# A change to a kernel

A Trainium2 kernel in Tile for eight cores. Each change is traced through the code before it is run; then its result is given, and at the end why.

## The inputs

From the reference program:

~~~python
kernel_name = 'mk_conv_preact_d2_conv_nchw128_9fb589'
~~~

The reference program's inputs, by name, type and shape, before any split over the cores:

~~~text
x: bfloat16 [16, 128, 48, 48]
L0_conv_p5_w: bfloat16 [1, 128, 48, 48]
L0_conv_w6: bfloat16 [128, 128]
L0_conv_w8: bfloat16 [64, 1, 1, 5]
L0_conv_w10: bfloat16 [128, 192]
L1_conv_dw_w: bfloat16 [128, 1, 7, 7]
L1_conv_dw_b: bfloat16 [128]
L1_conv_ln_g: bfloat16 [128]
L1_conv_ln_b: bfloat16 [128]
L1_conv_w1: bfloat16 [512, 128]
L1_conv_b1: bfloat16 [512]
L1_conv_w2: bfloat16 [128, 512]
L1_conv_b2: bfloat16 [128]
L1_conv_ls: bfloat16 [128]
~~~

## The kernel

This version passes the check below. Parts that the changes do not touch are left out, as marked.

~~~python
import contextlib
import ml_dtypes
import numpy as np
import concourse.tile as tile
from concourse import mybir, bass
from concourse.libnrt import PhysicalAddress, get_dma_mask_from_physical, logical_to_physical_core_id
BF = mybir.dt.bfloat16
F32 = mybir.dt.float32
I32 = mybir.dt.int32
ACT = mybir.ActivationFunctionType
OP = mybir.AluOpType
AX = mybir.AxisListType
ENG = mybir.EngineType
EPS = 1e-5
NPX = 2304
def input_shard_spec():
    return {"x": (("core_a", "core_b", "hbm"), None, None, None)}
def const_tables():
# ... lines 19 to 22 left out
    for ci in range(2):
        for px in range(64):
            t[2 * (63 - px) + ci, 256 + 64 * ci + px] = 1.0
    for ci in range(2):
        t[ci, 384:512] = (p % 2 == ci)
    for ci in range(2):
        t[2 * np.arange(64) + ci, 512 + 64 * ci + np.arange(64)] = 1.0
# ... lines 30 to 34 left out
        m[:, 128 * j:128 * j + 128] = ok.reshape(18, 128)
    return t.astype(ml_dtypes.bfloat16), g, m.astype(ml_dtypes.bfloat16)
def dap(t, offset, dims):
    a = t[:]
    return bass.AP(a.tensor, a.offset + offset, [list(d) for d in dims])
class Plan:
    LAT = 0.15
# ... lines 42 to 61 stand in the diff
    def order(self):
        self._ranks()
        left, ready_at = {}, {}
        for o in self.ops:
            if o["make"]:
                left[o["make"]] = left.get(o["make"], 0) + 1
        for o in self.ops:
# ... lines 69 to 73 left out
        todo, out = list(self.ops), []
        while todo:
            able = []
            for o in todo:
                if any(left[t] for t in o["need"]):
                    continue
                start = max([eng_free.get(o["eng"], 0.0)] + [ready_at[t] for t in o["need"]])
                if o["alloc"]:
                    busy = holds[o["alloc"][0]]
                    if len(busy) >= self.slots[o["alloc"][0]]:
                        ends = [e for _, e in busy if e is not None]
# ... lines 85 to 91 left out
            o = max((o for o in able if o["eng"] == first["eng"] and o["start"] <= first["start"] + self.LOOK),
                    key=lambda o: (o["rank"], -o["n"]))
            todo.remove(o)
            start = o["start"]
            end = start + o["dur"]
            eng_free[o["eng"]] = end
            if o["alloc"]:
                tag, key = o["alloc"]
# ... lines 100 to 105 left out
            if o["dma"] is not None:
                d0 = max(end + 0.9, dma_free)
                dma_free = d0 + o["dma"]
                done = dma_free + 1.1
            if o["free"]:
                for h in holds[where[o["free"]]]:
                    if h[0] == o["free"]:
                        h[1] = done
            if o["make"]:
                t = o["make"]
                left[t] -= 1
                ready_at[t] = max(ready_at.get(t, 0.0), done)
            out.append((start, len(out), o))
        out.sort(key=lambda e: e[:2])
        return [o for _, _, o in out]
def kernel(tc, ins, outs):
    nc = tc.nc
    x_in, out = ins["x"], outs[0]
    V, S, G, T = nc.vector, nc.scalar, nc.gpsimd, nc.tensor
    with tc.tile_pool(name="w", bufs=1) as wp, \
         tc.tile_pool(name="sb", bufs=1) as sp, \
         tc.tile_pool(name="st", bufs=2) as st, \
         tc.tile_pool(name="dr", bufs=1, space=bass.MemoryType.DRAM) as dp, \
         tc.tile_pool(name="ps2", bufs=2, space=bass.MemoryType.PSUM) as ps2, \
         tc.tile_pool(name="ps1", bufs=2, space=bass.MemoryType.PSUM) as ps1:
        plan = Plan({"big": 2, "a": 2, "b": 2})
        op = plan.op
        PS = {}
        def psum(tag, key, shape, dtype=F32):
            pool = ps2 if tag == "big" else ps1
            PS[key] = pool.tile(shape, dtype, name=key, tag=tag)
            return PS[key]
        ctab, gtab, mtab = const_tables()
        ctab, gtab, mtab = (nc.inline_tensor(t, name=n) for t, n in ((ctab, "ctab"), (gtab, "gtab"), (mtab, "mtab")))
        x = [wp.tile([128, NPX], BF, name=f"x{s}") for s in range(2)]
        dwt = wp.tile([128, 49], BF, name="dwt")
        cst = wp.tile([128, 640], BF, name="cst")
        gm4 = wp.tile([128, 128], F32, name="gm4")
        msk = wp.tile([18, 5, 128], BF, name="msk")
        w10 = wp.tile([128, 192], BF, name="w10")
        w8 = wp.tile([64, 5], BF, name="w8")
        w6 = wp.tile([128, 128], BF, name="w6")
        p5 = wp.tile([128, NPX], BF, name="p5")
        w1 = wp.tile([128, 4, 128], BF, name="w1")
        w2 = wp.tile([128, 512], BF, name="w2")
# ... lines 151 to 158 stand in the diff
        zrow = wp.tile([11, 208], BF, name="zrow")
        w10T = wp.tile([64, 384], BF, name="w10T")
        w6n = wp.tile([128, 128], BF, name="w6n")
        w8p = wp.tile([64, 3, 15], BF, name="w8p")
        wc = wp.tile([15, 128], BF, name="wc")
        w1T = wp.tile([128, 512], BF, name="w1T")
        w2T = wp.tile([128, 4, 128], BF, name="w2T")
        b1f = wp.tile([128, 4], F32, name="b1f")
        b2f = wp.tile([128, 1], F32, name="b2f")
        vecf = wp.tile([128, 6], F32, name="vecf")
        w1g = wp.tile([128, 4, 128], F32, name="w1g")
        w1c = wp.tile([128, 4, 128], BF, name="w1c")
        w2s = wp.tile([128, 512], BF, name="w2s")
        rs = wp.tile([128, 8], F32, name="rs")
        recv0 = wp.tile([128, 3, 7, 768], BF, name="recv0")
        d0 = dp.tile([2, 32, 8, 96], BF, name="d0")
        d2 = dp.tile([2, 8, 2, 32, 256], BF, name="d2")
        LP = NPX + 208
        P = dp.tile([10 * LP + 208], BF, name="timg")
        ident, pair = cst[:, 0:128], cst[:, 128:256]
        sel = [cst[:, 256:320], cst[:, 320:384]]
        par = cst[:, 384:512]
        csel = [cst[:, 512:576], cst[:, 576:640]]
# ... lines 182 to 190 stand in the diff
        load("ACT", cst[:], ctab[:, :], 0.5, "cst", -9)
        load("ACT", gm4[:], gtab[:, :], 0.2, "gm4", -8)
        load("ACT", w8[:], ins["L0_conv_w8"].rearrange("o a b c -> o (a b c)"), 0.03, "w8", -7)
        load("SP", w10[:], ins["L0_conv_w10"][:, :], 0.27, "w10", -8)
        load("SP", w6[:], ins["L0_conv_w6"][:, :], 0.18, "w6", -8)
# ... lines 196 to 240 stand in the diff
        load("SP", lnrow[:, 0, :], dap(ins["L1_conv_ln_g"], 0, [[0, 128], [1, 128]]), 0.2, "lnrow", 300)
        load("SP", lnrow[:, 1, :], dap(ins["L1_conv_ln_b"], 0, [[0, 128], [1, 128]]), 0.2, "lnrow", 300)
# ... lines 243 to 249 stand in the diff
            for k in range(3):
                T.transpose(pw[0:64, 128 * k:128 * k + 128], w10[:, k::3], ident)
            T.transpose(pw[:, 384:512], w6[:], ident)
        def pw_copy():
            S.activation(out=w10T[:], in_=PS["pw"][0:64, 0:384], func=ACT.Copy)
            S.activation(out=w6n[:], in_=PS["pw"][:, 384:512], func=ACT.Copy, scale=-1.0)
        def w8_copy():
            for k in range(3):
                V.tensor_copy(out=w8p[:, k, 5 * k:5 * k + 5], in_=w8[:])
        def pc_mm():
            pc = psum("b", "pc", [128, 128])
            for k in range(3):
                T.matmul(pc[0:15, :], lhsT=w8p[:, k, :], rhs=w10T[:, 128 * k:128 * k + 128], start=(k == 0), stop=(k == 2))
# ... lines 263 to 315 stand in the diff
                pg = psum("ab"[s], key, [128, 8])
                T.matmul(pg[:, 0:1 + k], lhsT=gm4[:], rhs=sv()[:, 0:1 + k], start=True, stop=True)
            def var():
                pg = PS[key]
                gs = st.tile([128, 2], F32, name="gs")
                nv = st.tile([128, 1], F32, name="nv")
                V.tensor_copy(out=gs[:, 0:1], in_=pg[:, 0:1])
                V.tensor_reduce(out=gs[:, 1:2], in_=pg[:, 1:1 + k], axis=AX.X, op=OP.add)
                V.scalar_tensor_tensor(out=nv[:], in0=gs[:, 0:1], scalar=gs[:, 0:1], in1=gs[:, 1:2], op0=OP.mult, op1=OP.subtract)
                V.tensor_scalar(out=nv[:], in0=nv[:], scalar1=-1.0, scalar2=0.0, op0=OP.mult, op1=OP.max)
# ... lines 326 to 351 stand in the diff
            ab = "ab"[s]
            sc = str(s)
            def stat_tiles():
                d["sv"] = st.tile([128, 3], F32, name="sv", tag=f"sv{s}")
                d["sv2"] = st.tile([128, 6], F32, name="sv2", tag=f"sv2{s}")
                d["xm"] = sp.tile([128, 2, NPX], BF, name=f"xm{s}", tag=f"s1{s}")
                d["xnT"] = sp.tile([128, 18, 128], BF, name=f"xnT{s}", tag=f"s2{s}")
                d["t6"] = sp.tile([128, 18, 128], BF, name=f"t6{s}", tag=f"s4{s}")
                d["mt"] = sp.tile([128, 128], BF, name=f"mt{s}", tag=f"mt{s}")
                d["mxn"] = st.tile([128, 1], BF, name="mxn", tag=f"mxn{s}")
                d["t1m"] = st.tile([128, 18], BF, name="t1m", tag=f"t1m{s}")
            stat_tiles()
            xn, mn = d["xm"][:, 0], d["xm"][:, 1]
            sv, sv2, xnT, t6, mt, mxn, t1m = (d[k] for k in ("sv", "sv2", "xnT", "t6", "mt", "mxn", "t1m"))
            if s == 0:
# ... lines 367 to 398 stand in the diff
                    pt = psum(ab, key, [128, 6, 128], BF)
                    for j in range(6):
                        T.transpose(pt[:, j, :], patch(xn, 6 * i + j), ident)
                def maxes(i=i):
                    m64 = sp.tile([128, 6, 64], BF, name="m64", tag=f"m64{i % 2}")
                    m32 = sp.tile([128, 6, 32], BF, name="m32", tag=f"m32{i % 2}")
                    c = slice(6 * i, 6 * i + 6)
# ... lines 406 to 415 stand in the diff
            def t1_mask():
                d["t1T"] = sp.tile([18, 5, 128], BF, name="t1T", tag="t1T")
                V.tensor_tensor(out=d["t1T"][:], in0=PS[f"pm{s}"][0:18, :].rearrange("p (o q) -> p o q", o=1).to_broadcast([18, 5, 128]),
                                in1=msk[:], op=OP.mult)
            po = 5 * s * LP + 208
# ... lines 421 to 440 stand in the diff
                def mm(k=k, n=n, key=key):
# ... lines 442 to 450 stand in the diff
                def mm(k=k, n=n, key=key):
                    p11 = psum(ab, key, [128, 4, 128])
                    for i in range(n):
                        T.matmul(p11[:, i, :], lhsT=patch(d["t1s"], k + i), rhs=wc[:], start=True, stop=True)
                def acc(k=k, n=n):
# ... lines 456 to 468 stand in the diff
                n = min(512, NPX - k)
# ... lines 470 to 497 stand in the diff
                    if hb == 0:
                        d["xT"] = sp.tile([128, 7, 7, 64], BF, name=f"xT{s}", tag=f"s4{s}")
                    px_ = psum(ab, key, [128, 7, 64])
                    for wb in range(7):
                        for ci in range(2):
# ... lines 503 to 515 stand in the diff
                def mm(g0=g0, n=n, key=key):
                    xT = d["xT"]
                    if g0 == 0:
                        d["yy"] = sp.tile([128, 2, 36, 64], BF, name=f"yy{s}", tag=f"s1{s}")
                    py = psum(ab, key, [128, 12, 36])
                    T.matmul(py[:, 0:n, :], lhsT=par, rhs=dwb2[:, g0:g0 + n].rearrange("p (g o) -> p g o", o=1).to_broadcast([128, n, 36]),
                             start=True, stop=False)
                    for g in range(g0, g0 + n):
                        gb, gs = g // 2, g % 2
                        for qw in range(2):
                            for qh in range(2):
                                o = 256 * qh + gs
                                T.matmul(py[:, g - g0, :], lhsT=tw[:, 32 * qw + gb, o:o + 255:2],
# ... lines 529 to 543 stand in the diff
                ms = st.tile([128, 2, 36], F32, name="ms")
# ... lines 545 to 574 stand in the diff
                        if hb == 0:
                            d["z"] = sp.tile([128, 48, 48], BF, name=f"z{s}", tag=f"s2{s}")
                        pz = psum(ab, key, [128, 8, 48])
                        for wb in range(6):
# ... lines 579 to 587 stand in the diff
                    key = f"ph{s}{p}{j}"
                    def mm(p=p, j=j, key=key):
                        ph = psum("big", key, [128, 2, 512])
                        for i in range(2):
                            T.matmul(ph[:, i, 0:384], lhsT=w1T[:, 128 * j:128 * j + 128],
                                     rhs=d["z"][:, 16 * p + 8 * i:16 * p + 8 * i + 8, :], start=True, stop=True)
                    def gelu(p=p, j=j, key=key):
                        if j == 0:
                            d["h"] = sp.tile([128, 4, 2, 384], BF, name="h", tag=f"h{(3 * s + p) % 2}")
# ... lines 597 to 604 stand in the diff
                        po_ = psum(ab, key, [128, 384])
                        for j in range(4):
                            T.matmul(po_[:], lhsT=w2T[:, j, :], rhs=d[f"h{p}"][:, j, i, :], start=(j == 0), stop=(j == 3))
# ... lines 608 to 619 stand in the diff
            recv1 = wp.tile([128, 3, 7, 768], BF, name="recv1", tag="tw")
            cur["stack"] = contextlib.ExitStack()
            cur["cc"] = cur["stack"].enter_context(
                tc.collective(replica_groups=[list(range(8))], shared_outs=[recv1[:]], sems=3, stream="second"))
            cur["recv"] = recv1
        def send(s, p):
            cc, recv = cur["cc"], cur["recv"]
            mine = x[s][:, 768 * p:768 * p + 768]
            for arm in tc.SwitchCoreId([ENG.Pool, ENG.SP], n=128):
                rank = arm.logical % 8
                base = arm.logical - rank
                if rank != 0:
# ... lines 632 to 634 left out
                    cc.remote_dma(recv[:, p, rank - 1, :], mine, remote_sem=cc.sems[p], pid=pa.pnc,
# ... lines 636 to 653 left out
        with tc.manual_schedule():
            for o in plan.order():
                o["fn"]()
        cur["stack"].close()
~~~

## The check

Each version is built for the chip and then run in the instruction-level simulator with its race detector on. The run must end, and the outputs must be finite and agree with the reference within bounds. A version can fail by a data race, a semaphore race, a deadlock, NaN or inf, wrong values, a read of memory that it has not written, or a refusal by the build. The simulator fills memory that was never written with NaN and refuses most reads of bytes that still belong to an earlier tile. Tile gives a tile its slot at its first write; tiles of one tag take their slots in the order in which the code first writes them, while other ready work may be reordered; a deadlock over slots is found when the kernel is built. The race detector takes semaphore waits and drains, with what follows from them, as order. Queue order serves between TensorE's matmuls and transposes, except in the row-tile case below; on another engine it does not order a compute instruction's write after an earlier compute instruction's read, whatever the distance. It also counts as data races, when nothing orders them, two engines on one PSUM bank and 32-partition quadrant, reads included; two matmuls from different row tiles of one tiling mode into one bank and quadrant; and two Pool instructions in which different Q7 cores both read or both write the same 16 partitions, the cores being counted from each operand's start partition. A wait on an engine's compute instruction covers its earlier compute instructions. Most reads of SBUF or PSUM bytes last written under another tensor's name are refused, padding included.

## Change 1, to the kernel above

~~~diff
--- before.py
+++ after.py
@@ -42,20 +42,27 @@
     LOOK = 0.15
     def __init__(self, slots):
         self.ops, self.slots = [], slots
-    def op(self, eng, dur, fn, need=(), make=None, alloc=None, free=None, prio=0, dma=None, tail=0.0):
+    def op(self, eng, dur, fn, need=(), make=None, alloc=None, free=None, prio=0, dma=None, tail=0.0, chain=None):
         need = (need,) if isinstance(need, str) else tuple(need)
         self.ops.append(dict(eng=eng, dur=dur, fn=fn, need=need, make=make, alloc=alloc, free=free,
-                             prio=prio, dma=dma, n=len(self.ops), tail=tail))
+                             dma=dma, n=len(self.ops), tail=tail, chain=chain or (eng, make)))
     def _ranks(self):
         users = {}
         for o in self.ops:
             for t in o["need"]:
                 users.setdefault(t, []).append(o)
+        last = {}
+        for o in reversed(self.ops):
+            o["next"] = last.get(o["chain"])
+            last[o["chain"]] = o
         def rank(o):
             if "rank" not in o:
                 cost = o["dur"] + self.LAT + (2.0 + o["dma"] if o["dma"] is not None else 0.0)
                 after = [rank(u) for u in users.get(o["make"], ())]
                 o["rank"] = cost + max([o["tail"]] + after)
+                if o["next"]:
+                    step = o["dur"] if o["dma"] is None else max(o["dur"], o["dma"])
+                    o["rank"] = max(o["rank"], step + rank(o["next"]))
             return o["rank"]
         for o in self.ops:
             rank(o)
@@ -151,8 +158,8 @@
         lnrow = wp.tile([128, 2, 128], BF, name="lnrow")
         vec = wp.tile([128, 6], BF, name="vec")
         dwb2 = wp.tile([128, 64], BF, name="dwb2")
+        epst = wp.tile([128, 1], F32, name="epst")
         warm = wp.tile([128, 1], F32, name="warm")
-        epst = wp.tile([128, 1], F32, name="epst")
         drow = [sp.tile([8, 32, 24, 2, 2], BF, name=f"drow{ci}", tag=f"h{ci}") for ci in range(2)]
         tw = wp.tile([128, 64, 512], BF, name="tw", tag="tw")
         xp = [wp.tile([128, 7, 56, 8], BF, name=f"xp{s}") for s in range(2)]
@@ -182,9 +189,10 @@
         xf = [x_in[s].rearrange("c h w -> c (h w)") for s in range(2)]
         def load(eng, o, i, cost, make, prio=0):
             q = {"SP": nc.sync, "ACT": S}[eng]
-            op(eng, 0.6, lambda: q.dma_start(out=o, in_=i), make=make, prio=prio, dma=cost)
-        op("DVE", 0.05, lambda: V.memset(epst[:], EPS), make="eps", prio=-9)
-        op("ACT", 1.4, lambda: S.activation(out=warm[:], in_=epst[:], func=ACT.Sqrt), need="eps", make="warm", prio=-5)
+            op(eng, 0.6, lambda: q.dma_start(out=o, in_=i), make=make, dma=cost)
+        op("DVE", 0.05, lambda: V.memset(epst[:], EPS), make="eps", tail=200)
+        op("ACT", 1.4, lambda: S.activation(out=warm[:], in_=epst[:], func=ACT.Sqrt), need="eps", make="warm", tail=150)
+        op("ACT", 1.4, lambda: S.activation(out=warm[:], in_=warm[:], func=ACT.Gelu_apprx_tanh), need=("gn10", "gn11", "sv20"), make="gel")
         for h in range(2):
             load("SP", x[0][:, 1152 * h:1152 * h + 1152], xf[0][:, 1152 * h:1152 * h + 1152], 0.87, f"x0{h}", -9)
         load("ACT", dwt[:], ins["L1_conv_dw_w"].rearrange("c o a b -> c (o a b)"), 0.07, "dwt", -9)
@@ -196,45 +204,45 @@
         load("SP", msk[:].rearrange("p a b -> p (a b)"), mtab[:, :], 0.06, "msk", -7)
         load("SP", x[1][:], xf[1], 1.76, "x1", -6)
         for ci in range(2):
-            op("DVE", 1.61, lambda ci=ci: V.memset(drow[ci][:].rearrange("a g b t s -> a (g b t s)").bitcast(F32), 0.0), make=f"drz{ci}", prio=-8)
-        op("DVE", 0.12, lambda: V.memset(zrow[:], 0.0), make="zrow", prio=-7)
-        op("DVE", 0.06, lambda: V.memset(w8p[:], 0.0), make="w8z", prio=-7)
+            op("Pool" if ci else "DVE", 1.61, lambda ci=ci: (G if ci else V).memset(drow[ci][:].rearrange("a g b t s -> a (g b t s)").bitcast(F32), 0.0), make=f"drz{ci}")
+        op("DVE", 0.12, lambda: V.memset(zrow[:], 0.0), make="zrow")
+        op("DVE", 0.06, lambda: V.memset(w8p[:], 0.0), make="w8z")
         for h in range(4):
-            op("Pool", 3.45, lambda h=h: G.memset(tw[:, 16 * h:16 * h + 16].rearrange("p a b -> p (a b)").bitcast(F32), 0.0), make="twz", prio=-8 + h)
+            op("Pool", 3.45, lambda h=h: G.memset(tw[:, 16 * h:16 * h + 16].rearrange("p a b -> p (a b)").bitcast(F32), 0.0), make="twz")
         def xp_zero(s):
             G.memset(xp[s][:, :, 0:3, :], 0.0)
             G.memset(xp[s][:, :, 51:56, :], 0.0)
             G.memset(xp[s][:, 0, 3:51, 0:3], 0.0)
             G.memset(xp[s][:, 6, 3:51, 3:8], 0.0)
         for s in range(2):
-            op("Pool", 0.85, lambda s=s: xp_zero(s), make=f"xpz{s}", prio=s)
+            op("Pool", 0.85, lambda s=s: xp_zero(s), make=f"xpz{s}")
         def pd_mm():
             pd = psum("a", "pd", [128, 7, 128], BF)
             for b in range(7):
                 T.transpose(pd[0:7, b, :], dwt[:, b::7], ident)
-        op("PE", 0.75, pd_mm, need=("dwt", "cst"), make="pd", alloc=("a", "pd"), prio=-3)
+        op("PE", 0.75, pd_mm, need=("dwt", "cst"), make="pd", alloc=("a", "pd"))
         for ci in range(2):
             def drow_copy(ci=ci):
                 S.activation(out=drow[ci][0:7, :, 7:14, ci, :],
                              in_=PS["pd"][0:7].rearrange("a b (g s t) -> a g b t s", s=2, t=2)[:, :, :, ci, :], func=ACT.Copy)
-            op("ACT", 0.42, drow_copy, need=("pd", f"drz{ci}"), make=f"drow{ci}", free="pd" if ci else None, prio=-3)
+            op("ACT", 0.42, drow_copy, need=("pd", f"drz{ci}"), make=f"drow{ci}", free="pd" if ci else None)
             op("SP", 0.6, lambda ci=ci: nc.sync.dma_start(out=d0[ci].rearrange("g a r -> a g r"), in_=drow[ci][:].rearrange("a g b t s -> a g (b t s)")),
-               need=f"drow{ci}", make=f"d0{ci}", dma=0.28, prio=-3)
+               need=f"drow{ci}", make=f"d0{ci}", dma=0.28)
         for ci in range(2):
             for qw in range(2):
                 op("SP", 0.6, lambda ci=ci, qw=qw: nc.sync.dma_start(
                     out=d2[ci, :, qw].rearrange("w g (a r) -> w (g a) r", r=32),
                     in_=dap(d0, ci * 32 * 768 + 32 * qw, [[4, 8], [96, 256], [1, 32]])),
-                   need=f"d0{ci}", make=f"d2{ci}", dma=0.9, prio=-2)
+                   need=f"d0{ci}", make=f"d2{ci}", dma=0.9)
         load("SP", p5[:], ins["L0_conv_p5_w"][0].rearrange("c h w -> c (h w)"), 1.76, "p5", -1)
-        op("SP", 0.6, lambda: nc.sync.dma_start(out=dap(P, 0, [[LP, 11], [1, 208]]), in_=zrow[:]), need="zrow", make="ppad", dma=0.03, prio=-2)
+        op("SP", 0.6, lambda: nc.sync.dma_start(out=dap(P, 0, [[LP, 11], [1, 208]]), in_=zrow[:]), need="zrow", make="ppad", dma=0.03)
         k = 0
         for h in range(8):
             for ci in range(2):
                 op("SP", 0.6, lambda h=h, ci=ci: nc.sync.dma_start(
                     out=tw[64 * ci + 8 * h:64 * ci + 8 * h + 8, :, 32 * (7 - h):32 * (7 - h) + 256],
                     in_=d2[ci].rearrange("w q g r -> w (q g) r")),
-                   need=(f"d2{ci}", "twz") + (("t1i0",) if k >= 6 else ()), make="tw", dma=0.76, prio=200 + k)
+                   need=(f"d2{ci}", "twz") + (("t1i0",) if k >= 6 else ()), make="tw", dma=0.76)
                 k += 1
         load("SP", w1[:], ins["L1_conv_w1"].rearrange("(k p) c -> p k c", p=128), 0.73, "w1", 300)
         load("SP", w2[:], ins["L1_conv_w2"][:, :], 0.36, "w2", 300)
@@ -243,7 +251,7 @@
         load("SP", vec[:, 0:4], ins["L1_conv_b1"].rearrange("(k p) -> p k", p=128), 0.2, "vec", 300)
         load("SP", vec[:, 4:5], dap(ins["L1_conv_b2"], 0, [[1, 128], [1, 1]]), 0.06, "vec", 300)
         load("SP", vec[:, 5:6], dap(ins["L1_conv_ls"], 0, [[1, 128], [1, 1]]), 0.06, "vec", 300)
-        op("DVE", 0.07, lambda: V.memset(dwb2[:], 0.0), make="dwbz", prio=-7)
+        op("DVE", 0.07, lambda: V.memset(dwb2[:], 0.0), make="dwbz")
         op("SP", 0.6, lambda: nc.sync.dma_start(out=dwb2[0:2, :], in_=dap(ins["L1_conv_dw_b"], 0, [[1, 2], [2, 64]])), need="dwbz", make="dwb", dma=0.06)
         def pw_mm():
             pw = psum("b", "pw", [128, 512], BF)
@@ -263,53 +271,42 @@
         def wc_copy():
             S.activation(out=wc[:, 1:128], in_=PS["pc"][0:15, 0:127], func=ACT.Copy)
             S.activation(out=wc[:, 0:1], in_=PS["pc"][0:15, 127:128], func=ACT.Copy)
-        op("PE", 0.6, pw_mm, need=("w10", "w6", "cst"), make="pw", alloc=("b", "pw"), prio=60)
-        op("ACT", 0.55, pw_copy, need="pw", make="w10T", free="pw", prio=60)
-        op("DVE", 0.21, w8_copy, need=("w8", "w8z"), make="w8p", prio=60)
-        op("PE", 0.32, pc_mm, need=("w8p", "w10T"), make="pc", alloc=("b", "pc"), prio=60)
-        op("ACT", 0.21, wc_copy, need="pc", make="wc", free="pc", prio=60)
+        op("PE", 0.6, pw_mm, need=("w10", "w6", "cst"), make="pw", alloc=("b", "pw"))
+        op("ACT", 0.55, pw_copy, need="pw", make="w10T", free="pw")
+        op("DVE", 0.21, w8_copy, need=("w8", "w8z"), make="w8p")
+        op("PE", 0.32, pc_mm, need=("w8p", "w10T"), make="pc", alloc=("b", "pc"))
+        op("ACT", 0.21, wc_copy, need="pc", make="wc", free="pc")
         lb = [lnrow[:, i:i + 1, :].to_broadcast([128, 4, 128]) for i in range(2)]
-        op("DVE", 0.07, lambda: V.tensor_copy(out=vecf[:], in_=vec[:]), need="vec", make="vecf", prio=900)
-        op("Pool", 1.1, lambda: G.tensor_tensor(out=w1g[:], in0=w1[:], in1=lb[1], op=OP.mult), need=("w1", "lnrow"), make="w1b", prio=900)
+        op("DVE", 0.07, lambda: V.tensor_copy(out=vecf[:], in_=vec[:]), need="vec", make="vecf")
+        op("Pool", 1.1, lambda: G.tensor_tensor(out=w1g[:], in0=w1[:], in1=lb[1], op=OP.mult), need=("w1", "lnrow"), make="w1b")
         def b1_red():
             V.tensor_reduce(out=rs[:, 4:8], in_=w1g[:], axis=AX.X, op=OP.add)
             V.tensor_tensor(out=b1f[:], in0=rs[:, 4:8], in1=vecf[:, 0:4], op=OP.add)
-        op("DVE", 0.8, b1_red, need=("w1b", "vecf"), make="b1f", prio=900)
-        op("Pool", 1.1, lambda: G.tensor_tensor(out=w1g[:], in0=w1[:], in1=lb[0], op=OP.mult), need="b1f", make="w1g", prio=900)
+        op("DVE", 0.8, b1_red, need=("w1b", "vecf"), make="b1f")
+        op("Pool", 1.1, lambda: G.tensor_tensor(out=w1g[:], in0=w1[:], in1=lb[0], op=OP.mult), need="b1f", make="w1g")
         def w1_center():
             V.tensor_reduce(out=rs[:, 0:4], in_=w1g[:], axis=AX.X, op=OP.add)
             V.tensor_scalar(out=rs[:, 0:4], in0=rs[:, 0:4], scalar1=1.0 / 128, scalar2=None, op0=OP.mult)
             for k in range(4):
                 V.tensor_scalar(out=w1c[:, k, :].rearrange("p (c g) -> p g c", c=2), in0=w1g[:, k, :].rearrange("p (g c) -> p g c", c=2),
                                 scalar1=rs[:, k:k + 1], scalar2=None, op0=OP.subtract)
-        op("DVE", 1.6, w1_center, need="w1g", make="w1c", prio=900)
+        op("DVE", 1.6, w1_center, need="w1g", make="w1c")
         def w2_scale():
             V.tensor_scalar(out=w2s[:], in0=w2[:], scalar1=vecf[:, 5:6], scalar2=None, op0=OP.mult)
             V.tensor_tensor(out=b2f[:], in0=vecf[:, 4:5], in1=vecf[:, 5:6], op=OP.mult)
-        op("DVE", 0.33, w2_scale, need=("w2", "vecf"), make="w2s", prio=900)
+        op("DVE", 0.33, w2_scale, need=("w2", "vecf"), make="w2s")
         def tr4(key, src):
             p = psum("b", key, [128, 512], BF)
             for k in range(4):
                 T.transpose(p[:, 128 * k:128 * k + 128], src(k), ident)
-        op("PE", 0.5, lambda: tr4("p1", lambda k: w1c[:, k, :]), need="w1c", make="p1", alloc=("b", "p1"), prio=900)
-        op("ACT", 0.48, lambda: S.activation(out=w1T[:], in_=PS["p1"][:], func=ACT.Copy), need="p1", make="w1T", free="p1", prio=900)
-        op("PE", 0.5, lambda: tr4("p2", lambda k: w2s[:, 128 * k:128 * k + 128]), need="w2s", make="p2", alloc=("b", "p2"), prio=900)
-        op("ACT", 0.48, lambda: S.activation(out=w2T[:].rearrange("p a b -> p (a b)"), in_=PS["p2"][:], func=ACT.Copy), need="p2", make="w2T", free="p2", prio=900)
-        def rsqrt(v, n):
-            ti = st.tile([128, n], I32, name="rq_i", tag=f"rqi{n}")
-            r = st.tile([128, n], F32, name="rq_r", tag=f"rqr{n}")
-            q = st.tile([128, n], F32, name="rq_q", tag=f"rqq{n}")
-            V.tensor_scalar(out=ti[:], in0=v.bitcast(I32), scalar1=1, scalar2=None, op0=OP.logical_shift_right)
-            V.tensor_scalar(out=r[:].bitcast(I32), in0=ti[:], scalar1=-1.0, scalar2=float(0x5f3759df), op0=OP.mult, op1=OP.add)
-            for _ in range(2):
-                V.tensor_tensor(out=q[:], in0=r[:], in1=r[:], op=OP.mult)
-                V.scalar_tensor_tensor(out=q[:], in0=q[:], scalar=-0.5, in1=v, op0=OP.mult, op1=OP.mult)
-                V.scalar_tensor_tensor(out=r[:], in0=q[:], scalar=1.5, in1=r[:], op0=OP.add, op1=OP.mult)
-            return r
+        op("PE", 0.5, lambda: tr4("p1", lambda k: w1c[:, k, :]), need="w1c", make="p1", alloc=("b", "p1"))
+        op("ACT", 0.48, lambda: S.activation(out=w1T[:], in_=PS["p1"][:], func=ACT.Copy), need="p1", make="w1T", free="p1")
+        op("PE", 0.5, lambda: tr4("p2", lambda k: w2s[:, 128 * k:128 * k + 128]), need="w2s", make="p2", alloc=("b", "p2"))
+        op("ACT", 0.48, lambda: S.activation(out=w2T[:].rearrange("p a b -> p (a b)"), in_=PS["p2"][:], func=ACT.Copy), need="p2", make="w2T", free="p2")
         def patch(t, i):
             return t[:, 128 * i:128 * i + 128]
         D = [dict(), dict()]
-        def gn(s, tag, sv, k, need, make, prio, newton):
+        def gn(s, tag, sv, k, need, make, prio, act):
             d = D[s]
             key = f"pg{tag}{s}"
             def mm():
@@ -326,26 +323,23 @@
                 d[key] = gs, nv
             def root():
                 sd = st.tile([128, 1], F32, name="sd")
-                S.activation(out=sd[:], in_=d[key][1][:], func=ACT.Sqrt, bias=epst[:])
+                if act:
+                    S.activation(out=sd[:], in_=d[key][1][:], func=ACT.Sqrt, bias=epst[:])
+                else:
+                    G.tensor_scalar(out=sd[:], in0=d[key][1][:], scalar1=EPS, scalar2=-0.5, op0=OP.add, op1=OP.pow)
                 d[key] += (sd,)
             def coef():
-                gs, nv = d[key][:2]
-                if newton:
-                    V.tensor_scalar(out=nv[:], in0=nv[:], scalar1=EPS, scalar2=None, op0=OP.add)
-                    r = rsqrt(nv[:], 1)
-                else:
+                gs, nv, r = d[key]
+                if act:
                     r = st.tile([128, 1], F32, name="rstd")
                     V.reciprocal(out=r[:], in_=d[key][2][:])
                 nb = st.tile([128, 1], F32, name="nb")
                 V.scalar_tensor_tensor(out=nb[:], in0=gs[:, 0:1], scalar=-1.0, in1=r[:], op0=OP.mult, op1=OP.mult)
                 d[tag] = r, nb
-            op("PE", 0.25, mm, need=(need, "gm4"), make=key, alloc=("ab"[s], key), prio=prio)
-            op("DVE", 0.6, var, need=key, make=key + "v", free=key, prio=prio)
-            if newton:
-                op("DVE", 2.0, coef, need=key + "v", make=make, prio=prio)
-            else:
-                op("ACT", 0.2, root, need=key + "v", make=key + "r", prio=prio)
-                op("DVE", 0.3, coef, need=key + "r", make=make, prio=prio)
+            op("PE", 0.25, mm, need=(need, "gm4"), make=key, alloc=("ab"[s], key))
+            op("DVE", 0.6, var, need=key, make=key + "v", free=key)
+            op("ACT" if act else "Pool", 0.2, root, need=key + "v", make=key + "r")
+            op("DVE", 0.3, coef, need=key + "r", make=make)
         def layer0(s):
             d = D[s]
             B = 1000 * s
@@ -367,32 +361,32 @@
                 bs = st.tile([128, 6, 6], F32, name="bs")
                 for k in range(6):
                     op("DVE", 0.47, lambda k=k: V.bn_stats(out=bs[:, k, :], in_=x[s][:, 384 * k:384 * k + 384]),
-                       need=f"x0{k // 3}", make="bs0", prio=1)
+                       need=f"x0{k // 3}", make="bs0")
                 def aggr():
                     mv = st.tile([128, 2], F32, name="mv")
                     V.bn_aggr(out=mv[:], in_=bs[:])
                     V.tensor_copy(out=sv[:, 0:1], in_=mv[:, 0:1])
                     V.scalar_tensor_tensor(out=sv[:, 1:2], in0=mv[:, 0:1], scalar=mv[:, 0:1], in1=mv[:, 1:2], op0=OP.mult, op1=OP.add)
-                op("DVE", 0.5, aggr, need="bs0", make="sv0", prio=2)
+                op("DVE", 0.5, aggr, need="bs0", make="sv0")
             else:
                 s6 = st.tile([128, 6], F32, name="s6")
                 for k in range(3):
                     c = slice(768 * k, 768 * k + 768)
                     op("ACT", 0.83, lambda k=k, c=c: S.activation(out=mn[:, c], in_=x[s][:, c], func=ACT.Copy, scale=1.0 / NPX, accum_out=s6[:, k:k + 1]),
-                       need="x1", make="s61", prio=B + 1)
+                       need="x1", make="s61")
                     op("ACT", 0.83, lambda k=k, c=c: S.activation(out=mn[:, c], in_=x[s][:, c], func=ACT.Square, scale=1.0 / 48, accum_out=s6[:, 3 + k:4 + k]),
-                       need="x1", make="s61", prio=B + 1)
+                       need="x1", make="s61")
                 op("DVE", 0.07, lambda: V.tensor_reduce(out=sv[:, 0:2], in_=s6[:].rearrange("p (a b) -> p a b", a=2), axis=AX.X, op=OP.add),
-                   need="s61", make="sv1", prio=B + 2)
-            gn(s, "gn1", lambda: sv, 1, "sv" + sc, "gn1" + sc, B + 3, False)
+                   need="s61", make="sv1")
+            gn(s, "gn1", lambda: sv, 1, "sv" + sc, "gn1" + sc, B + 3, True)
             def norm():
                 r, nb = d["gn1"]
                 V.tensor_scalar(out=xn, in0=x[s][:], scalar1=r[:, 0:1], scalar2=nb[:, 0:1], op0=OP.mult, op1=OP.add)
             def mean_xn():
                 r, nb = d["gn1"]
                 V.tensor_scalar(out=mxn[:], in0=sv[:, 0:1], scalar1=r[:, 0:1], scalar2=nb[:, 0:1], op0=OP.mult, op1=OP.add)
-            op("DVE", 0.8, norm, need="gn1" + sc, make="xn" + sc, prio=B + 4)
-            op("DVE", 0.2, mean_xn, need="gn1" + sc, make="mxn" + sc, prio=B + 40)
+            op("DVE", 0.8, norm, need="gn1" + sc, make="xn" + sc)
+            op("DVE", 0.2, mean_xn, need="gn1" + sc, make="mxn" + sc)
             for i in range(3):
                 key = f"pt{s}{i}"
                 def tr(i=i, key=key):
@@ -406,10 +400,10 @@
                     V.tensor_tensor(out=m64[:], in0=xnT[:, c, 0:64], in1=xnT[:, c, 64:128], op=OP.max)
                     V.tensor_tensor(out=m32[:], in0=m64[:, :, 0:32], in1=m64[:, :, 32:64], op=OP.max)
                     V.tensor_reduce(out=t1m[:, c], in_=m32[:], axis=AX.X, op=OP.max)
-                op("PE", 0.5, tr, need="xn" + sc, make=key, alloc=(ab, key), prio=B + 5)
+                op("PE", 0.5, tr, need="xn" + sc, make=key, alloc=(ab, key))
                 op("ACT", 0.7, lambda i=i, key=key: S.activation(out=xnT[:, 6 * i:6 * i + 6, :], in_=PS[key][:], func=ACT.Copy),
-                   need=key, make=key + "e", free=key, prio=B + 5)
-                op("DVE", 0.95, maxes, need=key + "e", make="t1m" + sc, prio=B + 6)
+                   need=key, make=key + "e", free=key)
+                op("DVE", 0.95, maxes, need=key + "e", make="t1m" + sc)
             def t1_tr():
                 pm = psum(ab, f"pm{s}", [128, 128], BF)
                 T.transpose(pm[0:18, :], t1m[:], ident)
@@ -421,20 +415,20 @@
             def t1_load():
                 d["t1s"] = sp.tile([15, NPX], BF, name=f"t1s{s}", tag="t1s")
                 nc.sync.dma_start(out=d["t1s"][:], in_=dap(P, po - 96 - 6, [[96, 3], [LP + 3, 5], [1, NPX]]))
-            op("PE", 0.12, t1_tr, need=("t1m" + sc, "cst"), make="pm" + sc, alloc=(ab, "pm" + sc), prio=B + 7)
-            op("DVE", 0.4, t1_mask, need=("pm" + sc, "msk"), make="t1T" + sc, free="pm" + sc, prio=B + 7)
+            op("PE", 0.12, t1_tr, need=("t1m" + sc, "cst"), make="pm" + sc, alloc=(ab, "pm" + sc))
+            op("DVE", 0.4, t1_mask, need=("pm" + sc, "msk"), make="t1T" + sc, free="pm" + sc)
             op("SP", 0.6, lambda: nc.sync.dma_start(out=dap(P, po, [[128, 18], [LP, 5], [1, 128]]), in_=d["t1T"][:]),
-               need=("t1T" + sc, "ppad"), make="tw" + "img" + sc, dma=0.13, prio=B + 7)
-            op("SP", 0.6, t1_load, need=("twimg" + sc,) + (("xnT12_0",) if s else ()), make="t1s" + sc, dma=0.2, prio=B + 8)
+               need=("t1T" + sc, "ppad"), make="tw" + "img" + sc, dma=0.13)
+            op("SP", 0.6, t1_load, need=("twimg" + sc,) + (("xnT12_0",) if s else ()), make="t1s" + sc, dma=0.2)
             if s == 0:
                 op("SP", 0.0, lambda: None, need="twimg0", make="t1i0")
             xv = xn.rearrange("c (h w) -> c h w", w=48)
             mv_ = mn.rearrange("c (h w) -> c h w", w=48)
             op("DVE", 1.24, lambda: V.tensor_tensor(out=mv_[:, :, 1:48], in0=xv[:, :, 1:48], in1=xv[:, :, 0:47], op=OP.min),
-               need="xn" + sc, make="mn" + sc, prio=B + 9)
+               need="xn" + sc, make="mn" + sc)
             op("DVE", 0.12, lambda: V.tensor_tensor(out=mv_[:, :, 0:1], in0=xv[:, :, 0:1], in1=xv[:, :, 47:48], op=OP.min),
-               need="xn" + sc, make="mn" + sc, prio=B + 9)
-            op("DVE", 1.27, lambda: V.tensor_tensor(out=mn, in0=mn, in1=p5[:], op=OP.mult), need=("mn" + sc, "p5"), make="t5" + sc, prio=B + 10)
+               need="xn" + sc, make="mn" + sc)
+            op("DVE", 1.27, lambda: V.tensor_tensor(out=mn, in0=mn, in1=p5[:], op=OP.mult), need=("mn" + sc, "p5"), make="t5" + sc)
             for k in range(0, 18, 4):
                 n = min(4, 18 - k)
                 key = f"p6{s}{k}"
@@ -442,9 +436,9 @@
                     p6 = psum(ab, key, [128, 4, 128])
                     for i in range(n):
                         T.matmul(p6[:, i, :], lhsT=patch(mn, k + i), rhs=w6n[:], start=True, stop=True)
-                op("PE", 0.4, mm, need=("t5" + sc, "w10T"), make=key, alloc=(ab, key), prio=B + 11)
+                op("PE", 0.4, mm, need=("t5" + sc, "w10T"), make=key, alloc=(ab, key))
                 op("ACT", 0.48, lambda k=k, n=n, key=key: S.activation(out=t6[:, k:k + n, :], in_=PS[key][:, 0:n], func=ACT.Copy),
-                   need=key, make="t6" + sc, free=key, prio=B + 11)
+                   need=key, make="t6" + sc, free=key)
             for k in range(0, 18, 4):
                 n = min(4, 18 - k)
                 key = f"p11{s}{k}"
@@ -456,13 +450,13 @@
                     pM = psum("big", f"pM{s}", [128, 128]) if k == 0 else PS[f"pM{s}"]
                     for i in range(k, k + n):
                         T.matmul(pM[:], lhsT=t6[:, i, :], rhs=xnT[:, i, :], start=(i == 0), stop=(i == 17))
-                op("PE", 0.4, mm, need=("t1s" + sc, "wc"), make=key, alloc=(ab, key), prio=B + 12)
+                op("PE", 0.4, mm, need=("t1s" + sc, "wc"), make=key, alloc=(ab, key))
                 op("DVE", 0.6, lambda k=k, n=n, key=key: V.tensor_tensor(out=xnT[:, k:k + n, :], in0=PS[key][:, 0:n], in1=xnT[:, k:k + n, :], op=OP.max),
-                   need=(key, "t1m" + sc), make=f"xnT12{s}{k}" if k < 16 else f"xnT12_{s}", free=key, prio=B + 12)
+                   need=(key, "t1m" + sc), make=f"xnT12{s}{k}" if k < 16 else f"xnT12_{s}", free=key)
                 op("PE", 0.4, acc, need=(f"xnT12{s}{k}" if k < 16 else f"xnT12_{s}", "t6" + sc), make="pM" + sc,
-                   alloc=("big", "pM" + sc) if k == 0 else None, prio=B + 13)
+                   alloc=("big", "pM" + sc) if k == 0 else None)
             op("DVE", 0.2, lambda: V.tensor_scalar(out=mt[:], in0=PS[f"pM{s}"][:], scalar1=float(1.0 / (np.sqrt(128.0) * 48.0)), scalar2=None, op0=OP.mult),
-               need="pM" + sc, make="mt" + sc, free="pM" + sc, prio=B + 14)
+               need="pM" + sc, make="mt" + sc, free="pM" + sc)
             def mean_mm():
                 T.matmul(psum(ab, f"pm1{s}", [128, 1])[:], lhsT=mt[:], rhs=mxn[:], start=True, stop=True)
             for i, k in enumerate(range(0, NPX, 512)):
@@ -470,28 +464,28 @@
                 key = f"p13{s}{k}"
                 def mm(k=k, n=n, key=key):
                     T.matmul(psum(ab, key, [128, 512])[:, 0:n], lhsT=mt[:], rhs=xn[:, k:k + n], start=True, stop=True)
-                op("PE", 0.4, mm, need="mt" + sc, make=key, alloc=(ab, key), prio=B + 15)
+                op("PE", 0.4, mm, need="mt" + sc, make=key, alloc=(ab, key))
                 op("DVE", 0.6, lambda k=k, n=n, key=key: V.tensor_tensor(out=x[s][:, k:k + n], in0=PS[key][:, 0:n], in1=x[s][:, k:k + n], op=OP.add),
-                   need=key, make=key + "x", free=key, prio=B + 15)
+                   need=key, make=key + "x", free=key)
                 op("ACT", 0.57, lambda k=k, n=n, i=i: S.activation(out=mn[:, k:k + n], in_=x[s][:, k:k + n], func=ACT.Square, scale=1.0 / 48, accum_out=sv2[:, 1 + i:2 + i]),
-                   need=(key + "x", "t6" + sc), make="sv2" + sc, prio=B + 15)
-            op("PE", 0.1, mean_mm, need=("mt" + sc, "mxn" + sc), make="pm1" + sc, alloc=(ab, "pm1" + sc), prio=B + 16)
+                   need=(key + "x", "t6" + sc), make="sv2" + sc)
+            op("PE", 0.1, mean_mm, need=("mt" + sc, "mxn" + sc), make="pm1" + sc, alloc=(ab, "pm1" + sc))
             op("DVE", 0.07, lambda: V.tensor_tensor(out=sv2[:, 0:1], in0=PS[f"pm1{s}"][:], in1=sv[:, 0:1], op=OP.add),
-               need="pm1" + sc, make="sv2" + sc, free="pm1" + sc, prio=B + 16)
+               need="pm1" + sc, make="sv2" + sc, free="pm1" + sc)
         def layer1(s):
             d = D[s]
             B = 1000 * s + 100
             ab = "ab"[s]
             sc = str(s)
             sv2 = d["sv2"]
-            gn(s, "gn2", lambda: sv2, 5, "sv2" + sc, "gn2" + sc, B, s == 1)
+            gn(s, "gn2", lambda: sv2, 5, "sv2" + sc, "gn2" + sc, B, False)
             x1v = x[s][:].rearrange("c (h w) -> c h w", w=48)
             def pad_norm():
                 r, nb = d["gn2"]
                 for o, i in ((xp[s][:, 1:6, 3:51, :], x1v[:, :, 5:45].rearrange("c h (b w) -> c b h w", w=8)),
                              (xp[s][:, 0, 3:51, 3:8], x1v[:, :, 0:5]), (xp[s][:, 6, 3:51, 0:3], x1v[:, :, 45:48])):
                     V.tensor_scalar(out=o, in0=i, scalar1=r[:, 0:1], scalar2=nb[:, 0:1], op0=OP.mult, op1=OP.add)
-            op("DVE", 1.2, pad_norm, need=("gn2" + sc, "xpz" + sc), make="xp" + sc, prio=B + 1)
+            op("DVE", 1.2, pad_norm, need=("gn2" + sc, "xpz" + sc), make="xp" + sc)
             for hb in range(7):
                 key = f"px{s}{hb}"
                 def mm(hb=hb, key=key):
@@ -503,13 +497,14 @@
                             T.matmul(px_[64 * ci:64 * ci + 64, wb, :],
                                      lhsT=xp[s][:, wb, 8 * hb:8 * hb + 8, :].rearrange("c h w -> c (h w)"),
                                      rhs=csel[ci], start=True, stop=True)
-                op("PE", 0.4, mm, need="xp" + sc, make=key, alloc=(ab, key), prio=B + 2)
+                op("PE", 0.4, mm, need="xp" + sc, make=key, alloc=(ab, key))
                 if hb % 2:
                     op("ACT", 0.43, lambda hb=hb, key=key: S.activation(out=d["xT"][:, hb], in_=PS[key][:], func=ACT.Copy),
-                       need=key, make="xT" + sc, free=key, prio=B + 2)
+                       need=key, make="xT" + sc, free=key)
                 else:
                     op("DVE", 0.53, lambda hb=hb, key=key: V.tensor_copy(out=d["xT"][:, hb], in_=PS[key][:]),
-                       need=key, make="xT" + sc, free=key, prio=B + 2)
+                       need=key, make="xT" + sc, free=key)
+            tst = ("big", "a")[s]
             for g0 in range(0, 64, 12):
                 n = min(12, 64 - g0)
                 key = f"py{s}{g0}"
@@ -529,15 +524,15 @@
                                          rhs=xT[:, qh:qh + 6, qw:qw + 6, g],
                                          start=False, stop=(qh == 1 and qw == 1 and g == g0 + n - 1))
                 def st_mm(g0=g0, n=n):
-                    pst = psum("big", f"pst{s}", [128, 2, 36, 4]) if g0 == 0 else PS[f"pst{s}"]
+                    pst = psum(tst, f"pst{s}", [128, 2, 36, 4]) if g0 == 0 else PS[f"pst{s}"]
                     for g in range(g0, g0 + n, 4):
                         T.matmul(pst[:], lhsT=pair, rhs=d["yy"][:, :, :, g:g + 4], start=(g == 0), stop=(g == 60))
-                op("PE", 0.2 + 0.11 * n, mm, need=("xT" + sc, "tw", "dwb", "xnT12_" + sc), make=key, alloc=(ab, key), prio=B + 3 + g0 / 100)
+                op("PE", 0.2 + 0.11 * n, mm, need=("xT" + sc, "tw", "dwb", "xnT12_" + sc), make=key, alloc=(ab, key), chain="conv" + sc)
                 op("ACT", 0.42, lambda g0=g0, n=n, key=key: S.activation(out=d["yy"][:, 0, :, g0:g0 + n].rearrange("p n g -> p g n"), in_=PS[key][:, 0:n, :], func=ACT.Copy),
-                   need=key, make=key + "y", free=key, prio=B + 4)
+                   need=key, make=key + "y", free=key)
                 op("DVE", 0.3, lambda g0=g0, n=n: V.tensor_tensor(out=d["yy"][:, 1, :, g0:g0 + n], in0=d["yy"][:, 0, :, g0:g0 + n], in1=d["yy"][:, 0, :, g0:g0 + n], op=OP.mult),
-                   need=key + "y", make=key + "q", prio=B + 4)
-                op("PE", 0.15 * (n // 4), st_mm, need=key + "q", make="pst" + sc, alloc=("big", "pst" + sc) if g0 == 0 else None, prio=B + 5)
+                   need=key + "y", make=key + "q")
+                op("PE", 0.15 * (n // 4), st_mm, need=key + "q", make="pst" + sc, alloc=(tst, "pst" + sc) if g0 == 0 else None)
             vr = st.tile([128, 36], F32, name="vr", tag=f"vr{s}")
             rb = st.tile([128, 36], BF, name="rb", tag=f"rb{s}")
             def ln_var():
@@ -545,30 +540,14 @@
                 V.tensor_reduce(out=ms[:], in_=PS[f"pst{s}"][:], axis=AX.X, op=OP.add)
                 V.tensor_tensor(out=vr[:], in0=ms[:, 0, :], in1=ms[:, 0, :], op=OP.mult)
                 V.tensor_tensor(out=vr[:], in0=ms[:, 1, :], in1=vr[:], op=OP.subtract)
-                if s == 0:
-                    V.tensor_scalar(out=vr[:], in0=vr[:], scalar1=0.0, scalar2=None, op0=OP.max)
-                else:
-                    V.tensor_scalar(out=vr[:], in0=vr[:], scalar1=0.0, scalar2=EPS, op0=OP.max, op1=OP.add)
-            op("DVE", 1.0, ln_var, need="pst" + sc, make="vr" + sc, free="pst" + sc, prio=B + 6)
-            if s == 0:
-                def ln_root():
-                    S.activation(out=vr[:], in_=vr[:], func=ACT.Sqrt, bias=epst[:])
-                    S.activation(out=warm[:], in_=vr[:, 0:1], func=ACT.Gelu_apprx_tanh)
-                def ln_rec():
-                    r = st.tile([128, 36], F32, name="r36")
-                    V.reciprocal(out=r[:], in_=vr[:])
-                    V.tensor_copy(out=rb[:], in_=r[:])
-                op("ACT", 0.25, ln_root, need=("vr0", "gn11"), make="vrr0", prio=B + 6)
-                op("DVE", 0.45, ln_rec, need="vrr0", make="rb0", prio=B + 6)
-            else:
-                def ln_newton():
-                    V.tensor_copy(out=rb[:], in_=rsqrt(vr[:], 36)[:])
-                op("DVE", 2.2, ln_newton, need="vr1", make="rb1", prio=B + 6)
+                V.tensor_scalar(out=vr[:], in0=vr[:], scalar1=0.0, scalar2=EPS, op0=OP.max, op1=OP.add)
+            op("DVE", 0.9, ln_var, need="pst" + sc, make="vr" + sc, free="pst" + sc)
+            op("Pool", 0.3, lambda: G.tensor_scalar(out=rb[:], in0=vr[:], scalar1=-0.5, scalar2=None, op0=OP.pow), need="vr" + sc, make="rb" + sc)
             for i in range(3):
                 def scale(i=i):
                     y = d["yy"][:, 0, 12 * i:12 * i + 12]
                     V.tensor_tensor(out=y, in0=y, in1=rb[:, 12 * i:12 * i + 12].rearrange("p (n o) -> p n o", o=1).to_broadcast([128, 12, 64]), op=OP.mult)
-                op("DVE", 0.87, scale, need="rb" + sc, make=f"yn{s}{i}", prio=B + 7 + 3 * i)
+                op("DVE", 0.87, scale, need="rb" + sc, make=f"yn{s}{i}")
                 for hb in (2 * i, 2 * i + 1):
                     key = f"pz{s}{hb}"
                     def mm(hb=hb, key=key):
@@ -579,9 +558,9 @@
                             for ci in range(2):
                                 T.matmul(pz[64 * ci:64 * ci + 64, :, 8 * wb:8 * wb + 8], lhsT=d["yy"][:, 0, 6 * hb + wb, :],
                                          rhs=sel[ci], start=True, stop=True)
-                    op("PE", 0.35, mm, need=f"yn{s}{i}", make=key, alloc=(ab, key), prio=B + 8 + 3 * i)
+                    op("PE", 0.35, mm, need=f"yn{s}{i}", make=key, alloc=(ab, key))
                     op("DVE", 0.47, lambda hb=hb, key=key: V.tensor_copy(out=d["z"][:, 8 * hb:8 * hb + 8, :], in_=PS[key][:]),
-                       need=key, make=f"z{s}{i}", free=key, prio=B + 8 + 3 * i)
+                       need=key, make=f"z{s}{i}", free=key)
             for p in range(3):
                 Q = B + 30 + 3 * p
                 for j in range(4):
@@ -597,8 +576,8 @@
                             d[f"h{p}"] = d["h"]
                         S.activation(out=d[f"h{p}"][:, j], in_=PS[key][:, :, 0:384], func=ACT.Gelu_apprx_tanh, bias=b1f[:, j:j + 1])
                     back = [f"po{(3 * s + p - 2) // 3}{(3 * s + p - 2) % 3}"] if 3 * s + p >= 2 else ["d00", "d01"]
-                    op("PE", 0.4, mm, need=(f"z{s}{p}", "w1T"), make=key, alloc=("big", key), prio=Q)
-                    op("ACT", 0.8, gelu, need=[key, "b1f", "vrr0"] + back, make=f"h{s}{p}", free=key, prio=Q)
+                    op("PE", 0.4, mm, need=(f"z{s}{p}", "w1T"), make=key, alloc=("big", key))
+                    op("ACT", 0.8, gelu, need=[key, "b1f", "gel"] + back, make=f"h{s}{p}", free=key, chain=f"gelu{s}")
                 for i in range(2):
                     key = f"po{s}{p}{i}"
                     def mm2(p=p, i=i, key=key):
@@ -608,12 +587,12 @@
                     def fin(p=p, i=i, key=key):
                         xo = x[s][:, 768 * p + 384 * i:768 * p + 384 * i + 384]
                         V.scalar_tensor_tensor(out=xo, in0=PS[key][:], scalar=b2f[:, 0:1], in1=xo, op0=OP.add, op1=OP.add)
-                    op("PE", 0.8, mm2, need=(f"h{s}{p}", "w2T"), make=f"po{s}{p}", alloc=(ab, key), prio=Q - 1)
-                    op("DVE", 0.53, fin, need=(f"po{s}{p}", "w2s"), make=f"out{s}{p}", free=key, prio=Q - 1)
+                    op("PE", 0.8, mm2, need=(f"h{s}{p}", "w2T"), make=f"po{s}{p}", alloc=(ab, key))
+                    op("DVE", 0.53, fin, need=(f"po{s}{p}", "w2s"), make=f"out{s}{p}", free=key)
                 op("Pool", 0.1, lambda p=p: send(s, p), need=[f"out{s}{p}"] + ([f"sent{s}{p - 1}"] if p else (["ctx2"] if s else [])),
                    make=f"sent{s}{p}", tail=4.4 * (6 - 3 * s - p))
             if s == 1:
-                op("Pool", 0.1, second, need=("sent02", "pst1"), make="ctx2", prio=B + 6)
+                op("Pool", 0.1, second, need=("sent02", "pst1"), make="ctx2")
         cur = {}
         def second():
             cur["stack"].close()
~~~

### Trace

1. The diff, in order.
 - `Plan.op` gains `chain`, and the dict loses `prio`.
 - `_ranks` links each op to the next of its chain and raises its rank.
 - `epst` and `warm` swap places in pool `wp`.
 - `eps` and `warm` get tails. A new ACT op `gel` rewrites `warm` in place.
 - `drow[1]` is zeroed on Pool.
 - All `prio=` arguments go from the op calls.
 - `rsqrt` and its tags `rqi/rqr/rqq` go.
 - `gn` takes `act`. When it is false, the root is a Pool `tensor_scalar` with `OP.pow` into `sd`.
 - gn2 of both samples uses that path.
 - `pst1` moves from PSUM tag `big` to `a`.
 - `py` ops are chained as `conv{s}` and gelus as `gelu{s}`.
 - LN's root becomes one Pool `pow` into `rb`; token `vrr0` becomes `gel`.

2. `prio` dropped from the dict. The printed selection is `key=lambda o: (o["rank"], -o["n"])`, and `start` is built from `eng_free`, `ready_at` and holds. No printed line of `order` reads `o["prio"]`. `op` still accepts `prio=0`, and `load` still takes its positional value. Some lines of `order` are left out. On the printed lines, `prio` was already dead.

3. Can `rank(o["next"])` recurse in a circle? `next` is always a later op of the same chain. A circle within one chain needs a later member that an earlier one depends on.
 - `("SP","tw")`: k=0..15, and k≥6 needs `t1i0`. No tw load is a producer for `twimg0`.
 - `conv0`: g0=0,12,...,60; none feeds an earlier `py`.
 - `gelu0`: p=0 j=0 through p=2 j=3, and `back` names only `d00`/`d01` or `po` of two groups before.
 - The `sv2` chain split by engine is likewise forward.
 
 The recursion likely ends. Its depth is a path of perhaps two hundred ops, so Python's limit is not in reach.

4. Ranks alter emission order, and several functions create a tile or PSUM key on their first trip. Does trip 0 still come first?
 - `px`: the even evacuations form a DVE chain 0,2,4,6 and the odd ones an ACT chain 1,3,5. With R as the rank of the user, evac 0 has about R+2.27, 2 has R+1.74, 1 has R+1.44, 4 has R+1.21, 3 has R+1.01, 6 has R+0.68 and 5 has R+0.58. All px ops share need and tag, hence start, so hb=0 is picked first and `d["xT"]` exists.
 - `pz`: chain `(DVE, z00)` puts hb=0 above hb=1.
 - `py`: `conv` gives strictly falling ranks, so `yy` is made at g0=0.
 - `ph`/gelu: `gelu{s}` puts j=0 above j=1 by at least 0.8, so `d["h"]` exists.
 - `p11`/`acc`: chain `(PE, pM0)` makes acc k=0 the highest, which passes down to `p11` k=0.

5. Accumulation first trips that also allocate: `st_mm` g0=0 has `alloc=(tst, ...)`, while g0=12 uses `PS[f"pst{s}"]`. Could g0=12 overtake when both `a` slots are held? It becomes ready only after the next `py` of 0.2 + 0.11·12 = 1.52 and its evacuation. Tag `a` then serves sample 0's `po0` tiles, and rank arbitrates freed slots. Overtaking needs both slots to be denied to g0=0 for over about 1.5. This is possible in principle; the exact plan cannot be computed here, since duration and hold lines are left out. It stays a small residual risk.

6. PSUM space and banks for `pst1` in `a`: [128,2,36,4] fp32 is 288·4 = 1152 bytes, below 2 KiB. `big` holds [128,2,512] fp32, two banks, times 2; `a` 2 and `b` 2: eight banks in all. `pst1` starts with `start=(g == 0)` and has its own bank while live, so no other group's clear reaches its bits. Sample 1's other tiles use `b`. `ln_var` frees `pst1` and depends on no `a` tile, so a permanent slot cycle does not close.

7. `gel`: `S.activation(out=warm[:], in_=warm[:], ...)` needs gn10, gn11 and sv20 but not token `warm`. Who writes `warm` first? The Sqrt op needs only `eps` and has tail 150. ACT can issue it within the first microseconds, whereas gn10 itself waits for x, six bn_stats and a matmul. So the Sqrt is emitted first, and Tile orders the read after the write. The value is Gelu(√(2e-5)) or near, finite and unused.

8. Table sets: `gel` needs gn10 and gn11, whose roots are the only remaining timed Sqrts. Even a reordering would cost only a load, because the back end places loads before activations, as the Trainium skill's ScalarE page says.

9. `drow[1]` on Pool: the memset views fp32 over partitions 0–7 in SBUF, which Pool may write. `drow_copy` needs `drz1`, and Tile waits across engines. Partition 7, read by the d0 DMA, still has its zeros. Each core serves the same partitions as in the other Pool memsets (all start at 0), so the Q7 overlap rule is not met. The tags `h0/h1` go to gelu tiles only after `d00`/`d01`.

10. Pool `pow`: `in0=d[key][1]` is `nv`, SBUF fp32 [128,1]; `vr` is SBUF fp32 [128,36]; outputs are `sd` fp32 and `rb` bf16, both SBUF. No PSUM operand reaches Pool. The Trainium skill does not say whether Pool takes `pow`; it is an elementwise tensor_scalar with immediates. Domain: `nv` is clipped by `op1=OP.max` at 0 and EPS is added; `vr` is `max 0` then `add EPS`. So the base is at least 1e-5, and the result at most about 316. No NaN.

11. `coef`: `gs, nv, r = d[key]` matches the three-tuple after `d[key] += (sd,)`. In the act case `r` is replaced by the reciprocal; otherwise `sd` is already the inverse root. `(add EPS, pow -0.5)` equals 1/√(var+EPS), the value Newton approximated.

12. Slots of `sd`: four tiles over two. In the order gn10, gn11, gn20, gn21, gn20 reuses gn10's slot, whose last reader is the reciprocal. gn21 reuses gn11's likewise. gn20's `sd` is held until `pad_norm(0)` with no later claimant. Were gn11 after gn20, gn21 could reuse gn20's slot, but sv21 comes only after all of sample 1's layer 0. `nb` already follows the same four-over-two pattern: `mean_xn` precedes sv2 through `pm1`.

13. `t1T` has one slot and t1_mask(1) carries no token for `twimg0`. SP gives `twimg0` a high rank (it leads to t1s0, p11, mt, gn2, conv0), and sample 1's mask needs x1, its six ACT statistics, gn11 and the transposes. The DMA is emitted well before.

14. Removed waits: `vrr0` implied gn11 and vr0. Gelu now waits on `gel` (gn11), and z needs rb, hence vr. No printed op still names `vrr0`. Pool's `rb1` may sit behind `second`, which waits for `pst1` and `sent02`, neither depending on `rb1`; no cycle.

15. Weighing: no certain fault was found. The riskiest access is `PS["pst1"]` in tag `a`; it is closed by the alloc on g0=0 and the chain rank over `(PE, pst1)`, apart from the residual of step 5. Next is Pool `pow` being refused. A pass is the forecast.

Verdict before the run: it passes the check (chance of passing: 80 in 100).

### Result

The version was refused by the build.

~~~text
AssertionError: tensor_scalar on nc.gpsimd: op0=add and op1=pow must each be one of bypass, add, subtract, mult, max, min, is_equal, is_gt, is_ge, is_le, is_lt, the Pool engine's TENSOR_SCALAR op set (neuron-cc: NCC_IXCG966 "Instruction engine check failed (Pool)"; a bit-vector op pair is a Vector-engine-only form there, NCC_IBIR766). not_equal and the bit-vector ops run on nc.vector.tensor_scalar; divide, pow, mod and abs_max on neither engine's tensor_scalar
~~~

## Trying a fix

The message names a Pool `tensor_scalar` with `op0=add` and `op1=pow`: the non-`act` branch of `root()` in `gn`, reached by gn2 of both samples since it passes False. `pow` is outside Pool's listed ops, and the message denies it to `nc.vector.tensor_scalar` too, so moving the call would not help. The LN line that makes `rb` has the same slip, with `pow` as `op0`. Both need an inverse root from accepted ops, and one without ACT's Sqrt saves table loads, since `gel` is placed after gn10 and gn11 only. The shift-and-Newton `rsqrt`, whose removal belongs to the change, supplies it on DVE. Its bit shift is a Vector-only form, so DVE is the proven place. The first group norms keep Sqrt.

~~~diff
--- before.py
+++ after.py
@@ -304,4 +304,15 @@
         op("PE", 0.5, lambda: tr4("p2", lambda k: w2s[:, 128 * k:128 * k + 128]), need="w2s", make="p2", alloc=("b", "p2"))
         op("ACT", 0.48, lambda: S.activation(out=w2T[:].rearrange("p a b -> p (a b)"), in_=PS["p2"][:], func=ACT.Copy), need="p2", make="w2T", free="p2")
+        def rsqrt(v, n):
+            ti = st.tile([128, n], I32, name="rq_i", tag=f"rqi{n}")
+            r = st.tile([128, n], F32, name="rq_r", tag=f"rqr{n}")
+            q = st.tile([128, n], F32, name="rq_q", tag=f"rqq{n}")
+            V.tensor_scalar(out=ti[:], in0=v.bitcast(I32), scalar1=1, scalar2=None, op0=OP.logical_shift_right)
+            V.tensor_scalar(out=r[:].bitcast(I32), in0=ti[:], scalar1=-1.0, scalar2=float(0x5f3759df), op0=OP.mult, op1=OP.add)
+            for _ in range(2):
+                V.tensor_tensor(out=q[:], in0=r[:], in1=r[:], op=OP.mult)
+                V.scalar_tensor_tensor(out=q[:], in0=q[:], scalar=-0.5, in1=v, op0=OP.mult, op1=OP.mult)
+                V.scalar_tensor_tensor(out=r[:], in0=q[:], scalar=1.5, in1=r[:], op0=OP.add, op1=OP.mult)
+            return r
         def patch(t, i):
             return t[:, 128 * i:128 * i + 128]
@@ -324,14 +335,14 @@
             def root():
                 sd = st.tile([128, 1], F32, name="sd")
-                if act:
-                    S.activation(out=sd[:], in_=d[key][1][:], func=ACT.Sqrt, bias=epst[:])
-                else:
-                    G.tensor_scalar(out=sd[:], in0=d[key][1][:], scalar1=EPS, scalar2=-0.5, op0=OP.add, op1=OP.pow)
+                S.activation(out=sd[:], in_=d[key][1][:], func=ACT.Sqrt, bias=epst[:])
                 d[key] += (sd,)
             def coef():
-                gs, nv, r = d[key]
+                gs, nv = d[key][:2]
                 if act:
                     r = st.tile([128, 1], F32, name="rstd")
                     V.reciprocal(out=r[:], in_=d[key][2][:])
+                else:
+                    V.tensor_scalar(out=nv[:], in0=nv[:], scalar1=EPS, scalar2=None, op0=OP.add)
+                    r = rsqrt(nv[:], 1)
                 nb = st.tile([128, 1], F32, name="nb")
                 V.scalar_tensor_tensor(out=nb[:], in0=gs[:, 0:1], scalar=-1.0, in1=r[:], op0=OP.mult, op1=OP.mult)
@@ -339,6 +350,9 @@
             op("PE", 0.25, mm, need=(need, "gm4"), make=key, alloc=("ab"[s], key))
             op("DVE", 0.6, var, need=key, make=key + "v", free=key)
-            op("ACT" if act else "Pool", 0.2, root, need=key + "v", make=key + "r")
-            op("DVE", 0.3, coef, need=key + "r", make=make)
+            if act:
+                op("ACT", 0.2, root, need=key + "v", make=key + "r")
+                op("DVE", 0.3, coef, need=key + "r", make=make)
+            else:
+                op("DVE", 2.0, coef, need=key + "v", make=make)
         def layer0(s):
             d = D[s]
@@ -543,5 +557,5 @@
                 V.tensor_scalar(out=vr[:], in0=vr[:], scalar1=0.0, scalar2=EPS, op0=OP.max, op1=OP.add)
             op("DVE", 0.9, ln_var, need="pst" + sc, make="vr" + sc, free="pst" + sc)
-            op("Pool", 0.3, lambda: G.tensor_scalar(out=rb[:], in0=vr[:], scalar1=-0.5, scalar2=None, op0=OP.pow), need="vr" + sc, make="rb" + sc)
+            op("DVE", 2.2, lambda: V.tensor_copy(out=rb[:], in_=rsqrt(vr[:], 36)[:]), need="vr" + sc, make="rb" + sc)
             for i in range(3):
                 def scale(i=i):
~~~

No `pow` stays on a printed line, and every Newton instruction stood in the passing kernel for sample 1. Each `rq` tag of a given `n` now serves two tiles over its two slots, so neither sample waits on the other; the space was already held before the change. Both roots have a base of at least 1e-5. The main risk is a fault hidden so far: the new ranks or `pst1` in tag `a` may upset the emission order. Chance of passing: 77 in 100.

The patched version passed the check.

The run confirms that the build takes the patched lines and that outputs agree; it was not run on a chip. The patch cures the fault for the check and adds no extra order. It gives up the Pool placement of the roots: gn2 and LN now take theirs on DVE for both samples, as only sample 1 did before the change; sample 0 used ACT's Sqrt and a DVE `reciprocal`. "after gn10 and gn11 only" is false: `gel` also needs `sv20`. The two roots were not tested separately.

## Why change 1 failed

The deciding rule is the builder's op set for Pool's `tensor_scalar`, as its assertion prints it. It comes from that message, not from the printed code. Before the change nothing met it: the Pool arithmetic printed was `mult`, and each inverse root was made by ACT's Sqrt with a DVE `reciprocal`, or by the Newton steps on DVE.

On a chip. The build refuses this version, so no program exists and nothing reaches a chip.

The trace in hindsight. Step 10 went wrong. It checked memory, dtype and domain rightly, left open whether Pool takes `pow`, and then passed the op as "an elementwise tensor_scalar with immediates". Step 15 named a refusal of it as a risk but still forecast a pass. The diff gave a hint: it deletes `rsqrt`, a bit-trick Newton root, and sample 0's `ln_root`/`ln_rec` pair, work that a one-instruction `pow` would have made pointless. No printed Pool instruction before the change uses `pow`. That is a hint, not proof, since the printed code does not state the op set.

Step 12 reasoned about four `sd` tiles; in the patched version only gn1 allocates `sd`. Step 14 put `rb1` on Pool behind `second`; the patched version makes it on DVE. Step 5's residual, `g0=12` overtaking the allocating `g0=0` for tag `a`, concerns lines that the patched version keeps, and it passed.

Two smaller statements were also false, without bearing on the result. Step 6 says that sample 1's other tiles use `b`; its `pM1` and `ph1` tiles use `big`. Step 7 takes the value in `warm` as √(2e-5); that Sqrt has no `bias=`, so its input is EPS alone and the value is about √(1e-5).

To carry over. When a change moves a `tensor_scalar` to the Pool engine with a new ALU op, check that op against the engine's `tensor_scalar` op set as its own step; here the message allows `pow` on neither Pool's nor the Vector engine's `tensor_scalar`. Legal memory, dtype and domain do not settle it.
